# A change to a kernel

A Trainium2 kernel in raw Bass. Each change is traced through the code before it is run; then its result is given, and at the end why.

## The inputs

From the reference program:

~~~python
kernel_name = 'mk_seq_preln_d1_jaxref_r8_32d78f'
~~~

The reference program's inputs, by name, type and shape:

~~~text
L0_attn_inputs: float32 [8, 512, 128]
L0_attn_ln1_g: float32 [128]
L0_attn_ln1_b: float32 [128]
L0_attn_Wq: float32 [128, 16, 8]
L0_attn_Wk: float32 [128, 16, 8]
L0_attn_Wv: float32 [128, 16, 8]
L0_attn_Whq: float32 [16, 8, 32]
L0_attn_Whk: float32 [16, 8, 32]
L0_attn_Wo: float32 [16, 8, 128]
L0_attn_ln2_g: float32 [128]
L0_attn_ln2_b: float32 [128]
L0_attn_W1: float32 [128, 512]
L0_attn_b1: float32 [512]
L0_attn_W2: float32 [512, 128]
L0_attn_b2: float32 [128]
L0_ffn_wqkv: float32 [2, 128, 1536]
L0_ffn_q_scale: float32 [2, 64]
L0_ffn_k_scale: float32 [2, 64]
L0_ffn_wo: float32 [2, 512, 128]
L0_ffn_ln_g: float32 [2, 128]
L0_ffn_ln_b: float32 [2, 128]
L0_ffn_w1: float32 [2, 128, 682]
L0_ffn_b1: float32 [2, 682]
L0_ffn_w2: float32 [2, 341, 128]
L0_ffn_b2: float32 [2, 128]
~~~

## The kernel

This version passes the check below. Parts that the changes do not touch are left out, as marked.

~~~python
from contextlib import ExitStack
import numpy as np
import concourse.bass as bass
from concourse import mybir
ALU = mybir.AluOpType
ACT = mybir.ActivationFunctionType
AX = mybir.AxisListType
F32 = mybir.dt.float32
F16 = mybir.dt.float16
BF16 = mybir.dt.bfloat16
P = 128
B, S, D = 8, 512, 128
DEPTH = 2
TPB = S // P
NT = B * TPB
H, DH, NB = 16, 8, 32
MLP = 512
SHIFT = 64.0
UNITS = 8
SLOTS = 4 * UNITS
LEAD_SCORES = 1
LEAD_MAX = 12
LEAD_PREP = 49
TILE_SLOTS = 8
# ... lines 25 to 33 stand in the diff
def in_range(x, count):
    return x if 0 <= x < count else None
def every(n, period, count):
    return n // period if n % period == 0 and 0 <= n // period < count else None
def streams(n):
    return {
        "scores": in_range(n + LEAD_SCORES, B * SLOTS),
        "max": in_range(n + LEAD_MAX, B * SLOTS),
        "exp": in_range(n, B * SLOTS),
        "pv": every(n - 2, 2, B * 16),
        "out": every(n - UNITS, UNITS, B * 4),
        "heads_out": every(n - UNITS - 2, UNITS, B * 4),
        "shift": every(n + 3, UNITS, B * 4),
        "att_t": every(n - SLOTS - 6, SLOTS, B),
        "proj": every(n - SLOTS - 8, SLOTS, B),
        "stats": every(n - SLOTS - 9, SLOTS, B),
    }
def tile_at_step(n, step):
    return every(n + LEAD_PREP - step, TILE_SLOTS, NT)
def bench_uses(n):
    early, late = [], []
    for uses, step, x in ((early, "qkv", tile_at_step(n, 2)),
                          (early, "clk", tile_at_step(n, 4)),
                          (early, "clq", tile_at_step(n, 6)),
                          (early, "proj", every(n - SLOTS - 7, SLOTS, B)),
                          (late, "heads_out", every(n - UNITS - 1, UNITS, B * 4)),
                          (late, "shift", every(n + 4, UNITS, B * 4)),
                          (late, "att_t", every(n - SLOTS - 5, SLOTS, B)),
                          (late, "xn", tile_at_step(n, -8))):
        if x is not None:
            uses.append((step, x))
    return early, late
STACK_PARTS = ((1, 0), (0, 0), (1, 1), (0, 1))
BENCH_BANKS = 3
BENCH_ORDER, BENCH_BANK, BENCH_BEFORE, BENCH_LAST = {}, {}, {}, {}
# ... lines 69 to 75 stand in the diff
def over_slots(slot):
    for n in range(FIRST_SLOT, LAST_SLOT):
        slot(n)
def before(use):
    return BENCH_BEFORE[use]
def bank_of(use):
    return BENCH_BANK[use]
def build(nc, a, debug=None):
    with ExitStack() as ctx:
        a["semaphores"] = ctx
        def sb(name, shape, dt=F32, c=ctx):
            return c.enter_context(nc.sbuf_tensor(name, shape, dt))
        X = sb("X", [P, NT, D])
        Z = sb("Z", [P, NT, D])
        R1 = sb("R1", [P, NT])
        stats = sb("stats", [P, NT, 6])
        XT = sb("XT", [P, B, S])
        mlp_w = mlp_weights(nc, a, ctx)
        layer_w = early_layer_weights(nc, a, ctx)
        clustered_attention(nc, a, X, Z, XT, R1, stats, mlp_w, layer_w["early_loads"])
        late_layer_weights(nc, a, ctx, layer_w)
        layer_w["ident"] = mlp_w["ident"]
        local_layers(nc, a, X, XT, Z[:].rearrange("p (b t) d -> p b (t d)", b=B), layer_w)
def _np_of(dtype):
    return mybir.dt.np(dtype)
def layouts(inputs):
    i = {k: np.ascontiguousarray(v) for k, v in inputs.items()}
    eye = np.zeros((P, P), np.float32)
    eye[np.arange(P), np.arange(P)] = 1
    def hash_blocks(w):
        out = np.zeros((H, DH, H, NB), np.float32)
        for h in range(H):
            out[h, :, h, :] = w[h]
        return out.reshape(P, H * NB)
    a = {
        "x": i["L0_attn_inputs"], "ident": eye, "ident16": eye.astype(np.float16),
        "wq": i["L0_attn_Wq"].reshape(P, P), "wk": i["L0_attn_Wk"].reshape(P, P),
        "wv": i["L0_attn_Wv"].reshape(P, P),
        "wqT": np.ascontiguousarray(i["L0_attn_Wq"].reshape(P, P).T),
        "wkT": np.ascontiguousarray(i["L0_attn_Wk"].reshape(P, P).T),
        "whq": hash_blocks(i["L0_attn_Whq"]), "whk": hash_blocks(i["L0_attn_Whk"]),
        "wo": i["L0_attn_Wo"].reshape(P, P),
        "ln1_g": i["L0_attn_ln1_g"].reshape(P, 1), "ln1_b": i["L0_attn_ln1_b"].reshape(P, 1),
    }
    swap = np.r_[LD // 2:LD, 0:LD // 2]
    gains = np.stack([np.stack([g, g[:, swap]], 1) for g in (i["L0_ffn_q_scale"], i["L0_ffn_k_scale"])], 1)
    def chunks(v):
        out = np.zeros((DEPTH, P, 2, len(HC)), np.float32)
        for side in range(2):
            for n, (c, m) in enumerate(HC):
                out[:, :m, side, n] = v[:, side * HID + c:side * HID + c + m]
        return out.reshape(DEPTH, P, -1)
    a |= {
        "mlp_w1": i["L0_attn_W1"], "mlp_w2": i["L0_attn_W2"],
        "mlp_b1": np.ascontiguousarray(i["L0_attn_b1"].reshape(MLP // P, P).T),
        "ln2_g": i["L0_attn_ln2_g"].reshape(P, 1), "ln2_b": i["L0_attn_ln2_b"].reshape(P, 1),
        "mlp_b2_rows": np.ascontiguousarray(np.broadcast_to(i["L0_attn_b2"], (P, D))),
        "identb": eye.astype(_np_of(BF16)), "band": band_mask().astype(_np_of(BF16)),
        "mean_of": np.full((P, P), 1.0 / D, np.float32),
        "wqkv": i["L0_ffn_wqkv"], "lwo": i["L0_ffn_wo"], "rot": rotary_tables(),
        "gains": np.ascontiguousarray(np.broadcast_to(gains.reshape(DEPTH, 1, -1), (DEPTH, P, 4 * LD))),
        "fw1": i["L0_ffn_w1"], "fb1": chunks(i["L0_ffn_b1"]),
        "fln": np.ascontiguousarray(np.stack([i["L0_ffn_ln_g"], i["L0_ffn_ln_b"]], 2)),
        "fb2": i["L0_ffn_b2"].reshape(DEPTH, P, 1), "fw2": i["L0_ffn_w2"],
    }
    return a
def mlp_weights(nc, a, ctx):
    def sb(name, shape):
        return ctx.enter_context(nc.sbuf_tensor("mlp_" + name, shape, F32))
    w = {"ident": sb("ident", [P, P]), "w1": sb("w1", [P, MLP]), "w2": sb("w2", [P, MLP // P, D]),
         "b1": sb("b1", [P, MLP // P]), "ln2": sb("ln2", [P, 2]), "b2_rows": sb("b2_rows", [P, D])}
    w["loads"] = [(w["ident"][:], a["ident"]), (w["w1"][:], a["mlp_w1"]),
                  (w["w2"][:], a["mlp_w2"].rearrange("(c p) d -> p c d", p=P)), (w["b1"][:], a["mlp_b1"]),
                  (w["ln2"][:, 0:1], a["ln2_g"]), (w["ln2"][:, 1:2], a["ln2_b"]),
                  (w["b2_rows"][:], a["mlp_b2_rows"])]
    return w
def early_layer_weights(nc, a, ctx):
# ... lines 153 to 175 left out
def clustered_attention(nc, a, X, Z, XT, R1, stats, weights, early_loads):
    mlp_loads = weights["loads"]
    with ExitStack() as ctx:
# ... lines 179 to 207 left out
        prob = sb("prob", [P, 4, 4, S])
        heads_raw = sb("heads_raw", [P, S])
        inv_sum = sb("inv_sum", [P, TPB, 4])
        att_tok = sb("att_tok", [P, TPB, H, DH])
        att_T = sb("att_T", [P, S])
        scores_ps = ps("scores_ps", [P, 2, S])
        max_ps = ps("max_ps", [P, 2, S])
        heads_ps = ps("heads_ps", [P, S])
        bench_ps = ps("bench", [P, BENCH_BANKS, S])
        in_stats = sb("in_stats", [P, NT, 6])
        moments = sb("in_moments", [P, NT, 2])
        dev, r0, var1 = sb("in_dev", [P, NT]), sb("in_r0", [P, NT]), sb("in_var1", [P, NT])
        dev1, minus_mean = sb("in_dev1", [P, NT]), sb("in_minus_mean", [P, NT])
        eps = sb("in_eps", [P, 2])
        loads = [(ident[:], a["ident"]), (ident16[:], a["ident16"]),
                 (w_qkv[:, 0, :], a["wq"]), (w_qkv[:, 1, :], a["wk"]), (w_qkv[:, 2, :], a["wv"]),
                 (w_qT[:, 0, :], a["wqT"]), (w_qT[:, 1, :], a["wkT"]),
                 (w_hash[:, 0, :], a["whq"]), (w_hash[:, 1, :], a["whk"]),
                 (w_o[:], a["wo"]), (ln1[:, 0:1], a["ln1_g"]), (ln1[:, 1:2], a["ln1_b"])] + mlp_loads
        loaded = [sem(f"in_loaded{b}") for b in range(B)]
        stats_done, moments_done, eps_set = sem("in_stats_done"), sem("in_moments_done"), sem("in_eps_set")
        dev_done, dev1_done = sem("in_dev_done"), sem("in_dev1_done")
        r0_done, r0_sq_done, var1_done = sem("in_r0_done"), sem("in_r0_sq_done"), sem("in_var1_done")
        r1_done, minus_mean_done = sem("in_r1_done"), sem("in_minus_mean_done")
        first_z_made, z_made = sem("first_z_made"), sem("z_made")
        w_loaded, folded, w_cl_made = sem("w_loaded"), sem("folded"), sem("w_cl_made")
        cleared, constants_set = sem("cleared"), sem("constants_set")
        bench_filled = sem("bench_filled")
        proj_added = sem("proj_added")
        xn_made = sem("xn_made")
        xnT_made = sem("xnT_made")
        qkv_made = sem("qkv_made")
        cl_max_made = [sem(f"cl_max_made{side}") for side in range(2)]
        cl_sub_made = [sem(f"cl_sub_made{side}") for side in range(2)]
        cl_exp_made = [sem(f"cl_exp_made{side}") for side in range(2)]
        cl_half_made = [sem(f"cl_half_made{side}") for side in range(2)]
        cl_quarter_made = [sem(f"cl_quarter_made{side}") for side in range(2)]
        cl_sum_made = [sem(f"cl_sum_made{side}") for side in range(2)]
        cl_inv_made = [sem(f"cl_inv_made{side}") for side in range(2)]
        cl_share_made = [sem(f"cl_share_made{side}") for side in range(2)]
        hi_made = [sem(f"hi_made{side}") for side in range(2)]
        lo_made = [sem(f"lo_made{side}") for side in range(2)]
        v_made = sem("v_made")
        stack_made = {(side, half): sem(f"stack_made_{side}{half}") for side, half in STACK_PARTS}
        max_scored = sem("max_scored")
        max_made = sem("max_made")
        shift_made = sem("shift_made")
        shift_row_made = sem("shift_row_made")
        shift_placed = sem("shift_placed")
        mlp_ident, w1, w2, b1, ln2, b2_rows = (weights[x] for x in ("ident", "w1", "w2", "b1", "ln2", "b2_rows"))
        room = stack[:, 0].rearrange("p s h q -> p (s h q)").bitcast(F32)
        hid = room[:, 0:2 * MC * S].rearrange("p (a c q) -> p a c q", a=2, c=MC)
        y, yT, base, w = (room[:, 2 * MC * S + i * 2 * S:2 * MC * S + (i + 1) * 2 * S].rearrange(
            "p (a q) -> p a q", a=2) for i in range(4))
        y, base, w = (x.rearrange("p a (t d) -> p a t d", t=TPB) for x in (y, base, w))
        mlp_eps, power = sb("mlp_eps", [P, 2, TPB]), sb("mlp_power", [P, TPB])
        in_moments = sb("mlp_in_moments", [P, NT, 2])
        in_var, in_inv, in_shift = (sb("mlp_in_" + x, [P, NT]) for x in ("var", "inv", "shift"))
        out_stats, out_moments = sb("mlp_out_stats", [P, 2, TPB, 6]), sb("mlp_out_moments", [P, 2, TPB, 2])
        out_var, out_inv, out_shift = (sb("mlp_out_" + x, [P, 2, TPB]) for x in ("var", "inv", "shift"))
        early_loaded = sem("early_loaded")
        powers_set, tok_stats_done = sem("powers_set"), sem("tok_stats_done")
        in_moments_done, in_var_done, in_inv_done, in_shift_done = (
            sem("mlp_in_" + x) for x in ("moments", "var", "inv", "shift"))
        y_made, turned, yT_made = sem("mlp_y_made"), sem("mlp_turned"), sem("mlp_yT_made")
        h_filled, h_made = sem("mlp_h_filled"), sem("mlp_h_made")
        o_filled, added = sem("mlp_o_filled"), sem("mlp_added")
        base_half, base_made = sem("mlp_base_half"), sem("mlp_base_made")
        out_stats_done, out_moments_done, out_var_done, out_inv_done, out_shift_done = (
            sem("mlp_out_" + x) for x in ("stats", "moments", "var", "inv", "shift"))
        w_made, out_turned, XT_made = sem("mlp_w_made"), sem("mlp_out_turned"), sem("mlp_XT_made")
        def tiles(buf, b):
            return buf[:, b * TPB:(b + 1) * TPB, :]
        def batch_or_none(b):
            return b if 0 <= b < B else None
        def mlp_at(n):
            return (n - MLP_SLOT) // MLP_STEPS - 1, (n - MLP_SLOT) % MLP_STEPS
        def run(slot):
# ... lines 286 to 294 stand in the diff
        heads_moved = sem("heads_moved")
        inv_made = sem("inv_made")
        att_made = sem("att_made")
        att_T_made = sem("att_T_made")
        block = ctx.enter_context(nc.Block())
        def pairs(ap):
            return ap.rearrange("p (a e) n -> p a e n", e=2)
        def in_stack(side, features, at, width, copies):
            runs = [[width, copies], [1, width]] if copies > 1 else [[1, width]]
            return bass.AP(stack_tok[:].tensor, side * H * P + (96 if features else 0) + at,
                           [[2 * H * P, P], [2 * P, H // 2], [32 if features else P + 32, 2]] + runs)
        def inverse_of(side):
            return cl_inv[:, side, :].unsqueeze(2).to_broadcast([P, H, NB])
        def features_of(x, side):
            return pairs(qkv[:, x % 2, side].rearrange("p (h f) -> p h f", f=DH))
        def share_of(x, side):
            return cl[:, x % 2, side].rearrange("p (h n) -> p h n", n=NB)
        def skipped(side):
            return TPB if side == 0 else 0
        @block.tensor
        def _(pe):
            pe.wait_ge(w_loaded, 16 * len(loads))
            for i in range(2):
                nc.tensor.matmul(max_ps[:, i, :], w_qT[:, i, :], w_hash[:, i, :],
                                 start=True, stop=True).then_inc(folded, 1)
            def bench_is_free(use):
                if before(use) is not None:
                    bench_is_read(before(use))
            def bench_is_read(use):
                step, x = use
                if step == "xn":
                    pe.wait_ge(xnT_made, x + 1)
                elif step == "qkv":
                    pe.wait_ge(qkv_made, x + 1)
                elif step in ("clq", "clk"):
                    pe.wait_ge(cl_sub_made[step == "clk"], x + 1)
                elif step == "heads_out":
                    pe.wait_ge(att_made, x + 1)
                elif step == "att_t":
                    pe.wait_ge(att_T_made, x + 1)
                elif step == "proj":
                    pe.wait_ge(proj_added, x + 1)
                elif step == "shift":
                    pe.wait_ge(shift_row_made, x + 1)
            def make_scores(u):
                par, g, kt, pr = u // SLOTS % 2, u // UNITS % 4, u % UNITS // 2, u % 2
                if u % UNITS == 0:
                    pe.wait_ge(shift_placed, 32 * (u // UNITS + 1))
                if u > 0:
                    pe.wait_ge(exp_made, u)
                for i in range(2):
                    h = 4 * g + 2 * pr + i
                    mm = nc.tensor.matmul(scores_ps[:, i, :], stack[:, par, 1, h, kt * P:(kt + 1) * P],
                                          stack[:, par, 0, h, :], start=True, stop=True)
                mm.then_inc(scored, 1)
            def make_max_scores(u):
                b, g, w = u // SLOTS, u // UNITS % 4, u % UNITS
                pair, qt, last = 2 * g + w % 2, w // 2, b * TPB + TPB - 1
                if g == 0 and w == 0:
                    pe.wait_ge(stack_made[1, 0], 16 * (last + 1))
                    pe.wait_ge(stack_made[0, 0], 16 * last)
                elif g == 0 and qt == 3:
                    pe.wait_ge(stack_made[0, 0], 16 * (last + 1))
                elif g == 2 and w == 0:
                    pe.wait_ge(stack_made[1, 1], 16 * (last + 1))
                    pe.wait_ge(stack_made[0, 1], 16 * (last + 1))
                if u > 0:
                    pe.wait_ge(max_made, u)
                for e in range(2):
                    rows = slice(FEATURES[e], FEATURES[e] + 3 * DH)
                    mm = nc.tensor.matmul(max_ps[:, e, :], stack[rows, b % 2, 0, 2 * pair + e, qt * P:(qt + 1) * P],
                                          stack[rows, b % 2, 1, 2 * pair + e, :], start=True, stop=True)
                mm.then_inc(max_scored, 1)
            def weight_values(c):
                par, g, kt = c // 16 % 2, c // 4 % 4, c % 4
                pe.wait_ge(exp_made, 2 * c + 2)
                if kt == 0:
                    if c // 4 > 0:
                        pe.wait_ge(heads_moved, c // 4)
                    if g == 0:
                        pe.wait_ge(v_made, TPB * (c // 16 + 1))
                for j in range(4):
                    mm = nc.tensor.matmul(heads_ps[32 * j:32 * j + 32, :],
                                          v_pad[:, par, kt, 4 * g + j, :],
                                          prob[:, c % 4, j, :],
                                          start=(kt == 0), stop=(kt == 3))
                mm.then_inc(pv_made, 1)
            def fill_bench(use):
                bench = bench_ps[:, bank_of(use), :]
                bench16 = bench.bitcast(F16)
                bench_is_free(use)
                step, x = use
                if step == "xn":
                    pe.wait_ge(xn_made, x + 1)
                    mm = nc.tensor.transpose(bench[:, 0:P], xn[:, x % 2, :], ident[:])
                elif step == "qkv":
                    pe.wait_ge(xnT_made, x + 1)
                    if x == 0:
                        pe.wait_ge(w_cl_made, 1)
                    mm = nc.tensor.matmul(bench[:, 0:3 * D], xnT[:, x % 2, :],
                                          w_qkv[:].rearrange("p a b -> p (a b)"), start=True, stop=True)
                elif step in ("clq", "clk"):
                    if x == 0:
                        pe.wait_ge(w_cl_made, 1)
                    mm = nc.tensor.matmul(bench, xnT[:, x % 2, :], w_cl[:, step == "clk", :],
                                          start=True, stop=True)
                elif step == "heads_out":
                    pe.wait_ge(heads_moved, x + 1)
                    for qt in range(TPB):
                        mm = nc.tensor.transpose(bench[:, qt * P:(qt + 1) * P],
                                                 heads_raw[:, qt * P:(qt + 1) * P], ident[:])
                elif step == "att_t":
                    pe.wait_ge(att_made, 4 * (x + 1))
                    for qt in range(TPB):
                        mm = nc.tensor.transpose(bench[:, qt * P:(qt + 1) * P],
                                                 att_tok[:, qt].rearrange("p h f -> p (h f)"), ident[:])
                elif step == "proj":
                    pe.wait_ge(att_T_made, x + 1)
                    for qt in range(TPB):
                        mm = nc.tensor.matmul(bench[:, qt * D:(qt + 1) * D],
                                              att_T[:, qt * P:(qt + 1) * P], w_o[:],
                                              start=True, stop=True)
                elif step == "shift":
                    pe.wait_ge(shift_made, x + 1)
                    for qt in range(TPB):
                        mm = nc.tensor.transpose(bench16[0:4, qt * P:(qt + 1) * P],
                                                 shift_tok[:, qt], ident16[:])
                mm.then_inc(bench_filled, 1)
            def slot(n):
                s, (early, late) = streams(n), bench_uses(n)
                if s["max"] is not None:
                    make_max_scores(s["max"])
                for use in early:
                    fill_bench(use)
                if s["pv"] is not None:
                    weight_values(s["pv"])
                if s["scores"] is not None:
                    make_scores(s["scores"])
                for use in late:
                    fill_bench(use)
            def turn_input(b):
# ... lines 436 to 443 stand in the diff
                    mm = nc.tensor.transpose(bench_ps[:, 2, i * P:(i + 1) * P], y[:, b % 2, i, :], mlp_ident[:])
# ... lines 445 to 457 stand in the diff
                nc.tensor.matmul(h_bank(b, c), w1[:, c * P:(c + 1) * P], yT[:, b % 2, :],
# ... lines 459 to 470 stand in the diff
                    for c in range(MC):
                        mm = nc.tensor.matmul(o_bank(b)[:, i * D:(i + 1) * D],
                                              hid[:, b % 2, c, i * P:(i + 1) * P], w2[:, c, :],
                                              start=(c == 0), stop=(c == MC - 1))
                mm.then_inc(o_filled, 1)
# ... lines 476 to 482 stand in the diff
                    mm = nc.tensor.transpose(bench_ps[:, 1, i * P:(i + 1) * P], w[:, b % 2, i, :], mlp_ident[:])
                mm.then_inc(out_turned, 1)
            def mlp_slot(n):
                m, k = mlp_at(n)
                if k == 0 and batch_or_none(m + 1) is not None:
                    turn_input(m + 1)
                if k == 0 and batch_or_none(m - 3) is not None:
                    turn_output(m - 3)
                if 1 <= k <= MC and batch_or_none(m) is not None:
                    first_product(m, k - 1)
                if k > MC and batch_or_none(m - 1) is not None:
                    second_product(m - 1, k - MC - 1)
            def both(n):
                if n < LAST_SLOT:
                    slot(n)
                mlp_slot(n)
            run(both)
        @block.vector
        def _(dve):
            nc.vector.memset(eps[:, 0:1], 1e-5)
            nc.vector.memset(eps[:, 1:2], 1e-6).then_inc(eps_set, 1)
            for b in range(B):
                dve.wait_ge(loaded[b], 16)
                for t in range(b * TPB, (b + 1) * TPB):
                    nc.vector.bn_stats(in_stats[:, t, :], X[:, t, :]).then_inc(stats_done, 1)
                    if t:
                        dve.wait_ge(stats_done, t)
                        nc.vector.bn_aggr(moments[:, t - 1, :], in_stats[:, t - 1, :])
            dve.wait_ge(stats_done, NT)
            nc.vector.bn_aggr(moments[:, NT - 1, :], in_stats[:, NT - 1, :]).then_inc(moments_done, 1)
            dve.wait_ge(moments_done, 1)
            dve.wait_ge(dev_done, 1)
            nc.vector.reciprocal(r0[:], dev[:]).then_inc(r0_done, 1)
            dve.wait_ge(r0_done, 1)
            nc.vector.tensor_tensor(var1[:], r0[:], r0[:], ALU.mult).then_inc(r0_sq_done, 1)
            dve.wait_ge(r0_sq_done, 1)
            nc.vector.tensor_tensor(var1[:], var1[:], moments[:, :, 1], ALU.mult).then_inc(var1_done, 1)
            nc.vector.scalar_tensor_tensor(out=minus_mean[:], in0=moments[:, :, 0], scalar=-1.0, in1=r0[:],
                                           op0=ALU.mult, op1=ALU.mult).then_inc(minus_mean_done, 1)
            for t in range(TPB):
                ins = nc.vector.tensor_scalar(Z[:, t, :], X[:, t, :], moments[:, t, 0:1], r0[:, t:t + 1],
                                              ALU.subtract, ALU.mult)
            ins.then_inc(first_z_made, 1)
            dve.wait_ge(dev1_done, 1)
            nc.vector.reciprocal(R1[:], dev1[:]).then_inc(r1_done, 1)
            def filled(step, x):
                dve.wait_ge(bench_filled, BENCH_ORDER[(step, x)] + 1)
                return bench_ps[:, bank_of((step, x)), :]
            def cluster_max(x, side):
                scores = filled(("clq", "clk")[side], x).rearrange("p (h n) -> p h n", n=NB)
                nc.vector.tensor_reduce(cl_max[:, x % 2, side, :], scores, AX.X,
                                        ALU.max).then_inc(cl_max_made[side], 1)
            def cluster_subtract(x, side):
                scores = filled(("clq", "clk")[side], x).rearrange("p (h n) -> p h n", n=NB)
                dve.wait_ge(cl_max_made[side], x + 1)
                if x >= 2:
                    dve.wait_ge(lo_made[side], x - 1)
                nc.vector.tensor_tensor(
                    cl[:, x % 2, side].rearrange("p (h n) -> p h n", n=NB), scores,
                    cl_max[:, x % 2, side, :].unsqueeze(2).to_broadcast([P, H, NB]),
                    ALU.subtract).then_inc(cl_sub_made[side], 1)
            def invert_sum(x, side):
                dve.wait_ge(cl_sum_made[side], x + 1)
                if x >= 1:
                    dve.wait_ge(cl_share_made[side], x)
                nc.vector.reciprocal(cl_inv[:, side, :], cl_sum[:, side, :]).then_inc(cl_inv_made[side], 1)
            def cluster_sum(x, side):
                dve.wait_ge(cl_quarter_made[side], x + 1 - skipped(side))
                nc.vector.tensor_reduce(cl_sum[:, side, :], cl_quarter[:, side], AX.X,
                                        ALU.add).then_inc(cl_sum_made[side], 1)
                invert_sum(x, side)
            def whole_query_chain(x):
                share = share_of(x, 0)
                dve.wait_ge(cl_exp_made[0], x + 1)
                nc.vector.tensor_reduce(cl_sum[:, 0, :], cl[:, x % 2, 0].rearrange("p (h n) -> p h n", n=NB), AX.X,
                                        ALU.add).then_inc(cl_sum_made[0], 1)
                invert_sum(x, 0)
                dve.wait_ge(cl_inv_made[0], x + 1)
                nc.vector.tensor_tensor(share, share, inverse_of(0), ALU.mult).then_inc(cl_share_made[0], 1)
                if x >= 1:
                    dve.wait_ge(stack_made[0, 0], 16 * x)
                    dve.wait_ge(stack_made[0, 1], 16 * x)
                else:
                    dve.wait_ge(constants_set, 1)
                feat = features_of(x, 0)
                dve.wait_ge(qkv_made, x + 1)
                for copy in range(2):
                    nc.vector.tensor_copy(in_stack(0, 1, copy * DH, DH, 1), feat)
                dve.wait_ge(cl_share_made[0], x + 1)
                for copy in range(2):
                    ins = nc.vector.tensor_copy(in_stack(0, 0, copy * NB, NB, 1), pairs(share))
                ins.then_inc(hi_made[0], 1)
                dve.wait_ge(hi_made[0], x + 1)
                nc.vector.tensor_tensor(in_stack(0, 1, 2 * DH, DH, 1), feat, in_stack(0, 1, DH, DH, 1), ALU.subtract)
                nc.vector.tensor_tensor(in_stack(0, 0, 2 * NB, NB, 1), pairs(share), in_stack(0, 0, NB, NB, 1),
                                        ALU.subtract).then_inc(lo_made[0], 1)
            def heads_out(x):
                v = filled("heads_out", x).rearrange("p (q j f) -> p q j f", q=TPB, j=4)
                nc.vector.reciprocal(inv_sum[:], v[:, :, :, DH]).then_inc(inv_made, 1)
                dve.wait_ge(inv_made, x + 1)
                if x % 4 == 0 and x // 4 > 0:
                    dve.wait_ge(att_T_made, x // 4)
                nc.vector.tensor_tensor(att_tok[:, :, 4 * (x % 4):4 * (x % 4) + 4, :],
                                        v[:, :, :, 0:DH],
                                        inv_sum[:].unsqueeze(3).to_broadcast([P, TPB, 4, DH]),
                                        ALU.mult).then_inc(att_made, 1)
            def add_projection(x):
                zz = Z[:, x * TPB:(x + 1) * TPB, :]
                nc.vector.tensor_tensor(zz, filled("proj", x).rearrange("p (t d) -> p t d", d=D), zz,
                                        ALU.add).then_inc(proj_added, 1)
            def token_stats(x):
                dve.wait_ge(proj_added, x + 1)
                for t in range(x * TPB, (x + 1) * TPB):
                    nc.vector.bn_stats(stats[:, t, :], Z[:, t, :]).then_inc(tok_stats_done, 1)
                dve.wait_ge(tok_stats_done, (x + 1) * TPB)
                for t in range(x * TPB, (x + 1) * TPB):
                    nc.vector.bn_aggr(in_moments[:, t, :], stats[:, t, :]).then_inc(in_moments_done, 1)
            def input_shift(b):
                at = slice(b * TPB, (b + 1) * TPB)
                dve.wait_ge(in_inv_done, b + 1)
                nc.vector.scalar_tensor_tensor(out=in_shift[:, at], in0=in_moments[:, at, 0], scalar=-1.0,
                                               in1=in_inv[:, at], op0=ALU.mult, op1=ALU.mult
                                               ).then_inc(in_shift_done, 1)
            def add_second(b):
                par = b % 2
                dve.wait_ge(o_filled, 2 * (b + 1))
                dve.wait_ge(base_made, b + 1)
                nc.vector.tensor_tensor(tiles(X, b), o_bank(b).rearrange("p (t d) -> p t d", d=D),
                                        base[:, par], ALU.add).then_inc(added, 1)
                dve.wait_ge(added, b + 1)
                for i in range(TPB):
                    nc.vector.bn_stats(out_stats[:, par, i], X[:, b * TPB + i, :]).then_inc(out_stats_done, 1)
                dve.wait_ge(out_stats_done, (b + 1) * TPB)
                if b - 1 > 0:
                    dve.wait_ge(out_var_done, b - 1)
                for i in range(TPB):
                    nc.vector.bn_aggr(out_moments[:, par, i], out_stats[:, par, i]).then_inc(out_moments_done, 1)
            def output_shift(b):
                par = b % 2
                dve.wait_ge(out_inv_done, b + 1)
                if b - 1 > 0:
                    dve.wait_ge(w_made, b - 1)
                nc.vector.scalar_tensor_tensor(out=out_shift[:, par], in0=out_moments[:, par, :, 0], scalar=-1.0,
                                               in1=out_inv[:, par], op0=ALU.mult, op1=ALU.mult
# ... lines 627 to 635 stand in the diff
                    add_second(m - 1)
            def row_maxima(u):
                w, grp = u % UNITS, u // UNITS
                dve.wait_ge(max_scored, u + 1)
                nc.vector.tensor_reduce(row_max[:, grp % 2, w // 2, :, w % 2], max_ps[:], AX.X,
                                        ALU.max).then_inc(max_made, 1)
            def slot(n):
                s = streams(n)
                for step, task, side in ((5, cluster_max, 1), (6, cluster_subtract, 1), (7, cluster_max, 0),
                                         (8, cluster_subtract, 0), (9, cluster_sum, 1), (11, cluster_sum, 0)):
                    x = tile_at_step(n, step)
                    if x is not None and task == cluster_sum and side == 0 and x < TPB:
                        whole_query_chain(x)
                    elif x is not None:
                        task(x, side)
                if s["heads_out"] is not None:
                    heads_out(s["heads_out"])
                if s["proj"] is not None:
                    add_projection(s["proj"])
                if s["stats"] is not None:
                    token_stats(s["stats"])
                if s["max"] is not None:
                    row_maxima(s["max"])
            def both(n):
                if n < LAST_SLOT:
                    slot(n)
                mlp_slot(n)
            run(both)
        @block.scalar
        def _(act):
            act.wait_ge(eps_set, 1)
            act.wait_ge(moments_done, 1)
            nc.scalar.activation(dev[:], moments[:, :, 1], ACT.Sqrt, bias=eps[:, 0:1]).then_inc(dev_done, 1)
            act.wait_ge(w_loaded, 16 * len(loads))
            nc.scalar.activation(w_qkv[:, 0, :], w_qkv[:, 0, :], ACT.Copy, scale=LOGIT_SCALE * float(DH) ** -0.5)
            act.wait_ge(var1_done, 1)
            nc.scalar.activation(dev1[:], var1[:], ACT.Sqrt, bias=eps[:, 1:2]).then_inc(dev1_done, 1)
            act.wait_ge(folded, 2)
            for i in range(2):
                ins = nc.scalar.activation(w_cl[:, i, :], max_ps[:, i, :], ACT.Copy)
            ins.then_inc(w_cl_made, 1)
            act.wait_ge(minus_mean_done, 1)
            def standardise(t):
                nc.scalar.activation(Z[:, t, :], X[:, t, :], ACT.Identity, bias=minus_mean[:, t:t + 1],
                                     scale=r0[:, t:t + 1]).then_inc(z_made, 1)
            def filled(step, x):
                act.wait_ge(bench_filled, BENCH_ORDER[(step, x)] + 1)
                return bench_ps[:, bank_of((step, x)), :]
            def exponentiate(u):
                c, pr = u // 2, u % 2
                act.wait_ge(scored, u + 1)
                if c >= 4:
                    act.wait_ge(pv_made, c - 3)
                nc.scalar.activation(prob[:, c % 4, 2 * pr:2 * pr + 2, :], scores_ps[:],
                                     ACT.Exp, scale=1.0 / LOGIT_SCALE).then_inc(exp_made, 1)
            def turn_input(x):
                nc.scalar.activation(xnT[:, x % 2, :], filled("xn", x)[:, 0:P], ACT.Identity,
                                     bias=ln1[:, 1:2], scale=ln1[:, 0:1]).then_inc(xnT_made, 1)
            def take_qkv(x):
                bench = filled("qkv", x)
                if x >= 2:
                    act.wait_ge(v_made, x - 1)
                    act.wait_ge(lo_made[0], x - 1)
                    act.wait_ge(lo_made[1], x - 1)
                nc.scalar.activation(qkv[:, x % 2].rearrange("p a b -> p (a b)"), bench[:, 0:3 * D],
                                     ACT.Copy).then_inc(qkv_made, 1)
            def shift_tokens(grp):
                act.wait_ge(max_made, UNITS * (grp + 1))
                if grp > 0:
                    act.wait_ge(shift_row_made, grp)
                nc.scalar.activation(shift_tok[:], row_max[:, grp % 2].rearrange("p q e j -> p q (e j)"), ACT.Copy,
                                     scale=1.0 / SHIFT).then_inc(shift_made, 1)
            def shift_rows(x):
                bench = filled("shift", x)
                if x > 0:
                    act.wait_ge(shift_placed, 32 * x)
                nc.scalar.activation(shift_row[:], bench.bitcast(F16)[0:4, 0:S], ACT.Copy).then_inc(shift_row_made, 1)
# ... lines 713 to 716 left out
            def slot(n):
# ... lines 718 to 727 left out
                if s["out"] is not None:
# ... lines 729 to 732 left out
                    nc.scalar.activation(heads_raw[:], heads_ps[:], ACT.Copy).then_inc(heads_moved, 1)
# ... lines 734 to 741 left out
            def centre(b):
                act.wait_ge(in_shift_done, b + 1)
                if b == 0:
                    act.wait_ge(scored, (B - 1) * SLOTS)
                elif b - 1 > 0:
# ... lines 747 to 752 left out
            def take_yT(b):
                act.wait_ge(turned, b + 1)
                if b - 1 > 0:
                    act.wait_ge(h_filled, MC * (b - 1))
                nc.scalar.activation(yT[:, b % 2, :], bench_ps[:, 2, :], ACT.Identity, bias=ln2[:, 1:2],
                                     scale=ln2[:, 0:1]).then_inc(yT_made, 1)
            def hidden(b, c):
                act.wait_ge(h_filled, MC * b + c + 1)
                if b - 1 > 0:
                    act.wait_ge(o_filled, 2 * (b - 1))
                nc.scalar.activation(hid[:, b % 2, c, :], h_bank(b, c), ACT.Relu,
                                     bias=b1[:, c:c + 1]).then_inc(h_made, 1)
# ... lines 765 to 772 left out
            def take_turned(b):
# ... lines 774 to 776 left out
                nc.scalar.activation(XT[:, b, :], bench_ps[:, 1, :], ACT.Copy).then_inc(XT_made, 1)
            def mlp_slot(n):
                m, k = mlp_at(n)
                if k == 1 and batch_or_none(m + 1) is not None:
                    take_yT(m + 1)
                if 2 <= k < 2 + MC and batch_or_none(m) is not None:
                    hidden(m, k - 2)
                if k == MC and batch_or_none(m - 3) is not None:
                    take_turned(m - 3)
                if k == MLP_STEPS - 1 and batch_or_none(m + 2) is not None:
                    centre(m + 2)
                if k == MLP_STEPS - 1 and batch_or_none(m - 2) is not None:
# ... lines 789 to 795 left out
        def _(pool):
# ... lines 797 to 870 left out
            def add_base(b):
                if b == 0:
                    pool.wait_ge(scored, (B - 1) * SLOTS)
                elif b - 1 > 0:
                    pool.wait_ge(added, b - 1)
# ... lines 876 to 890 left out
            def mlp_slot(n):
                m, k = mlp_at(n)
                b = every(n - SLOTS - 10, SLOTS, B)
                if b is not None:
                    invert_input(b)
                if k == 2 and batch_or_none(m - 1) is not None:
                    add_base(m - 1)
                if k == MLP_STEPS - 1 and batch_or_none(m - 1) is not None:
# ... lines 899 to 905 left out
        def _(sp):
# ... lines 907 to 919 left out
            def turn_stack(x, side, half):
                b, t = x // TPB, x % TPB
                sp.wait_ge(lo_made[side], x + 1)
                if t == 0 and b >= 2:
                    sp.wait_ge(scored, SLOTS * (b - 2) + 16 * (half + 1))
# ... lines 925 to 952 left out
def local_layers(nc, a, X, XT, C, weights):
    tag = "la_"
    with ExitStack() as ctx:
# ... lines 956 to 1004 left out
        h_made = sem("h_made")
# ... lines 1006 to 1136 left out
        def _(pe):
# ... lines 1138 to 1154 left out
            def project(T, use):
                b, t = T // TPB, T % TPB
                if t == 0 and use == PROJ_Q:
                    pe.wait_ge(h_made, 2 * (b + 1))
# ... lines 1159 to 1240 left out
            def gated(f, i):
# ... lines 1242 to 1245 left out
                if f % B == 0:
# ... lines 1247 to 1249 left out
                    elif i == 1:
# ... lines 1251 to 1628 left out
        def _(pool):
# ... lines 1630 to 1662 left out
            def shift_tokens(b):
# ... lines 1664 to 1668 left out
                nc.gpsimd.tensor_copy(hT[0:64, b % 2, :], x[0:64, :]).then_inc(h_made, 1)
                pool.wait_ge(h_made, 2 * b + 1)
                nc.gpsimd.tensor_copy(hT[64:P, b % 2, 1:S], x[64:P, 0:S - 1]).then_inc(h_made, 1)
                pool.wait_ge(h_made, 2 * (b + 1))
# ... lines 1673 to 1721 left out
~~~

## The check

Each version is built for the chip and then run in the instruction-level simulator with its race detector on. The run must end, and the outputs must be finite and agree with the reference within bounds. A version can fail by a data race, a semaphore race, a deadlock, NaN or inf, wrong values, a read of memory that it has not written, or a refusal by the build. The simulator fills memory that was never written with NaN and refuses most reads of bytes that still belong to an earlier tile.

## Change 1, to the kernel above

~~~diff
--- before.py
+++ after.py
@@ -25,9 +25,9 @@
 FIRST_STEP, LAST_STEP = -10, 18
 FIRST_SLOT = FIRST_STEP - LEAD_PREP
 LAST_SLOT = B * SLOTS + 16
-MLP_SLOT = B * SLOTS - 17
+MLP_SLOT = B * SLOTS - 30
 MLP_STEPS = 7
-TWO_BANKS = MLP_SLOT - 3
+ONE_BANK = MLP_SLOT - 3
 MC = MLP // P
 LOGIT_SCALE = 10.0
 FEATURES = (96, 0)
@@ -69,7 +69,7 @@
 for _n in range(FIRST_SLOT, LAST_SLOT):
     for _u in (*bench_uses(_n)[0], *bench_uses(_n)[1]):
         BENCH_ORDER[_u] = len(BENCH_ORDER)
-        _banks = BENCH_BANKS if _n < TWO_BANKS else BENCH_BANKS - 1
+        _banks = BENCH_BANKS if _n < ONE_BANK else 1
         BENCH_BANK[_u] = BENCH_ORDER[_u] % _banks
         BENCH_BEFORE[_u] = BENCH_LAST.get(BENCH_BANK[_u])
         BENCH_LAST[BENCH_BANK[_u]] = _u
@@ -286,9 +286,11 @@
             for n in range(FIRST_SLOT, MLP_SLOT + MLP_STEPS * (B + 4)):
                 slot(n)
         def h_bank(b, c):
-            return max_ps[:, c % 2, :] if b < 3 or c < 2 else scores_ps[:, c % 2, :]
+            if b < 2:
+                return bench_ps[:, 1, :]
+            return max_ps[:, c % 2, :] if b == 2 or c < 2 else scores_ps[:, c % 2, :]
         def o_bank(b):
-            return bench_ps[:, 2, :] if b < 2 else bench_ps[:, 0, :] if b % 2 == 0 else heads_ps[:]
+            return bench_ps[:, 2, :] if b < 4 else heads_ps[:] if b % 2 == 0 else bench_ps[:, 0, :]
         scored = sem("scored")
         exp_made = sem("exp_made")
         pv_made = sem("pv_made")
@@ -436,8 +438,8 @@
                 pe.wait_ge(y_made, b + 1)
                 if b == 0:
                     bench_is_read(BENCH_LAST[2])
-                elif b in (3, 4):
-                    pe.wait_ge(added, b - 2)
+                elif 2 <= b < 6:
+                    pe.wait_ge(added, b - 1)
                 else:
                     pe.wait_ge(yT_made, b)
                 for i in range(TPB):
@@ -445,13 +447,15 @@
                 mm.then_inc(turned, 1)
             def first_product(b, c):
                 pe.wait_ge(yT_made, b + 1)
-                if b == 0 and c < 2:
+                if b == 0 and c == 0:
+                    bench_is_read(BENCH_LAST[1])
+                elif b < 2:
+                    pe.wait_ge(h_made, MC * b + c)
+                elif b == 2 and c < 2:
                     pe.wait_ge(max_made, B * SLOTS)
-                elif b < 3:
-                    pe.wait_ge(h_made, MC * b + c - 1)
                 elif b == 3 and c >= 2:
                     pe.wait_ge(exp_made, B * SLOTS)
-                elif b == 3:
+                elif b < 4:
                     pe.wait_ge(h_made, MC * b + c - 1)
                 else:
                     pe.wait_ge(h_made, MC * (b - 1) + c + 1)
@@ -459,12 +463,12 @@
                                  start=True, stop=True).then_inc(h_filled, 1)
             def second_product(b, half):
                 pe.wait_ge(h_made, MC * (b + 1))
-                if b < 2:
-                    pe.wait_ge(yT_made, b + 3)
-                elif b == 2:
+                if b < 4:
+                    pe.wait_ge(yT_made, b + 2)
+                elif b == 4:
+                    pe.wait_ge(heads_moved, B * 4)
+                elif b == 5:
                     bench_is_read(BENCH_LAST[0])
-                elif b == 3:
-                    pe.wait_ge(heads_moved, B * 4)
                 else:
                     pe.wait_ge(added, b - 1)
                 for i in (2 * half, 2 * half + 1):
@@ -476,7 +480,7 @@
             def turn_output(b):
                 pe.wait_ge(w_made, b + 1)
                 if b == 0:
-                    bench_is_read(BENCH_LAST[1])
+                    pe.wait_ge(h_made, 2 * MC)
                 else:
                     pe.wait_ge(XT_made, b)
                 for i in range(TPB):
@@ -627,9 +631,8 @@
                                                ).then_inc(out_shift_done, 1)
             def mlp_slot(n):
                 m, k = mlp_at(n)
-                b = every(n - SLOTS - 11, SLOTS, B)
-                if b is not None:
-                    input_shift(b)
+                if k == 1 and batch_or_none(m + 2) is not None:
+                    input_shift(m + 2)
                 if k == 1 and batch_or_none(m - 2) is not None:
                     output_shift(m - 2)
                 if k == MLP_STEPS - 1 and batch_or_none(m - 1) is not None:
~~~

### Trace

1. Diff, in order.
- Constants: MLP_SLOT goes from 239 to 226 (B*SLOTS = 256); TWO_BANKS = 236 becomes ONE_BANK = 223. MLP_STEPS stays 7 and MC is 4.
- Bench table: from slot 223 on, every bench use takes bank 0 instead of rotating over two banks.
- `h_bank`: b < 2 moves to bench bank 1; b == 2 uses max_ps; b >= 3 is unchanged.
- `o_bank`: b < 4 uses bench bank 2; b = 4, 6 use heads_ps; b = 5, 7 use bench bank 0.
- PE `turn_input`: b = 2..5 wait `added >= b - 1`; before, b = 3, 4 waited `added >= b - 2`.
- `first_product`: new guards on BENCH_LAST[1], h_made, max_made.
- `second_product`: b < 4 waits yT_made b + 2; b = 4 waits heads_moved 32; b = 5 waits BENCH_LAST[0].
- `turn_output(0)`: waits h_made 8.
- DVE `input_shift(b)` moves from slot 43 + 32b to k == 1 with m + 2 = b.

2. Bench table. Is bank 0 alone able to carry the uses from slot 223? They are heads_out 27 at 225, shift 29 at 228, att_t 6 at 229, proj 6 at 231, heads_out 28 at 233, shift 30 at 236, heads_out 29 at 241, shift 31 at 244, heads_out 30 at 249, heads_out 31 at 257, att_t 7 at 261, proj 7 at 263. The last xn, qkv, clk and clq uses fall at 191, 201, 203 and 205, so none are left.
Tightest pair: att_t 6 (slot 229, late) now waits shift_row_made 30. The shift 29 fill is at slot 228; its ACT read comes at slot 229 through `every(n + 3, ...)`, and exp 229 needs scored 230, given by the scores PE issues at slot 228. Proj 6 at 231 needs att_T_made 7, a wait it has anyway. Heads_out 28 at 233 needs proj_added 7, from DVE slot 232. Every reader depends on earlier PE work only. `BENCH_BEFORE` for heads_out 27 is the last use of bank 0, so the handover is guarded.

3. Banks 1 and 2 after slot 223. The last three uses before 223 are shift 28 (220), heads_out 26 (217) and shift 27 (212), which are consecutive in the rotation and hence in three different banks. `bench_is_read(BENCH_LAST[2])` and `bench_is_read(BENCH_LAST[1])` therefore cover the final reads of those banks.

4. Input shift. b = 0 is at slot 220 and b = 7 at 269, or 220 + 7b. Pool runs invert_input(b) at 42 + 32b: b = 6 at 234 against shift 262, b = 7 at 266 against 269. Does centre(b) still follow? ACT runs centre(b) at 225 + 7b, and it waits `in_shift_done, b + 1`. The in_shift columns are separate per batch. `dve.wait_ge(in_inv_done, b + 1)` closes the read of in_inv.

5. Earlier use of the stack room. centre(0) at slot 225 writes y in stack[:, 0]. It waits `scored, (B - 1) * SLOTS` = 224, so the scores of batch 6 (parity 0, u up to 223) are complete. Its max scores were issued earlier on PE, and the Trainium skill's TensorE page says matmuls complete in program order. Batch 7 has parity 1. No overlap.

6. PE program order of MLP steps. `mlp_at(n)` gives m = (n - 226) // 7 - 1.
- n = 226: m = -1, k = 0: turn_input(0), waits y_made 1 and bank 2 read.
- n = 233: m = 0, k = 0: turn_input(1), waits y_made 2 and yT_made 1; take_yT(0) is on ACT at 227. Fine.
- n = 234..237: m = 0, k = 1..4: first_product(0, 0..3). c = 0 waits bank 1; c = 1, 2, 3 wait h_made 1, 2, 3. ACT hidden(0, c) runs at 235..238 on h_filled c + 1. This makes progress.
- n = 240: m = 1, k = 0: turn_input(2).
- n = 241..244: first_product(1, c).
- n = 245, 246: m = 1, k = 5, 6: second_product(0, 0) and second_product(0, 1).
- n = 247: turn_input(3).
- n = 252, 253: second_product(1, ...).

7. Can turn_input(2) at n = 240 pass? With b = 2 it takes `elif 2 <= b < 6: pe.wait_ge(added, b - 1)`, that is `added >= 1`. The increment of `added` is in DVE add_second(b): add_second(0) starts with `dve.wait_ge(o_filled, 2 * (b + 1))` = 2. o_filled is raised by `mm.then_inc(o_filled, 1)` in second_product, once per half, and the first calls are second_product(0, 0) and (0, 1) at n = 245 and 246. These come after turn_input(2) in the same PE stream.
So PE waits for added 1, DVE (slot 246) waits for o_filled 2, and PE is what must raise it. No printed line raises either semaphore elsewhere.

8. Could the order be read wrongly? The removed code gives a check: second_product(0) waited `yT_made, b + 3` = 3, the read of turn_input(2), and turn_input(3) waited `added` 1. That fits the order T0 T1 T2 S0 T3 S1 derived above. The new waits suit T1 S0 T2 S1, where each second product sits one turn earlier, but the calls in PE `mlp_slot`, `turn_input(m + 1)` at k == 0 and `second_product(m - 1, k - MC - 1)` at k > MC, are unchanged. Line offsets between the hunks (+4 before and after) leave no hidden edit there. With b = 3 the same happens: added 2 at n = 247, while second_product(1) is at 252.

9. Does MLP_SLOT matter? No; in offsets, turn_input(2) is at 14 and second_product(0) at 19, 20, whatever the start. Sequencer waits hold the stream, so later PE instructions cannot go round this one; the only reorder the Trainium skill gives PE is of weight loads.

10. Remaining places, briefly. o_bank: b = 4 after heads_moved 32 (ACT slot 256, PE slot 273); b = 5 after proj_added 8; b = 6 waits added 5 and b = 7 waits added 6, each covering the same bank's previous read. turn_output(0) at 254 waits h_made 8, all reads of bench bank 1 by hidden(0) and hidden(1). h_bank for b = 2: max_ps after max_made 256 for c < 2, then h_made 8 + c - 1. These are consistent, but PE never reaches them.

11. Weighing. No race was found in the part that runs before PE slot 240: banks 1 and 2 are handed over with waits and the stack room is guarded. The circular wait at turn_input(2) holds on every schedule and is met first. The forecast is a deadlock, with PE waiting on `added >= 1` and DVE on `o_filled >= 2`.

Verdict before the run: it deadlocks (chance of passing: 2 in 100).

### Result

The version deadlocked.

~~~text
DeadlockException: Deadlock detected!
simulate(): machine quiescent with 33 timeline(s) still parked — deadlock:
  core 0 I-3044: parked on SemWait { wait: SyncWait { sync_type: semaphore, id: 173, ant_name: Some("mlp_added"), wait_mode: sem_ge_imm, wait_value: Some(1), wait_reg: None }, receive_overhead_ns: 29 }
  core 0 I-5091: parked on SemWait { wait: SyncWait { sync_type: semaphore, id: 155, ant_name: Some("max_scored"), wait_mode: sem_ge_imm, wait_value: Some(254), wait_reg: None }, receive_overhead_ns: 7 }
[cut]
~~~

## Trying a fix

Step 7 found it: `mlp_added` at 1 is PE's wait in `turn_input(2)`. `max_scored` at 254 parks DVE in slot 241, before `add_second(0)`, since PE stopped at 240. The message is cut. The repair needs bank 2's real order: T0 T1 T2 S0 T3 S1 T4 S2 T5 S3 T6 T7.

~~~diff
--- before.py
+++ after.py
@@ -439,6 +439,6 @@
                 if b == 0:
                     bench_is_read(BENCH_LAST[2])
-                elif 2 <= b < 6:
-                    pe.wait_ge(added, b - 1)
+                elif 3 <= b < 7:
+                    pe.wait_ge(added, b - 2)
                 else:
                     pe.wait_ge(yT_made, b)
@@ -465,5 +465,5 @@
                 pe.wait_ge(h_made, MC * (b + 1))
                 if b < 4:
-                    pe.wait_ge(yT_made, b + 2)
+                    pe.wait_ge(yT_made, b + 3)
                 elif b == 4:
                     pe.wait_ge(heads_moved, B * 4)
~~~

Turns 3 to 6 now wait for the add that read products 0 to 3, and those products wait for the read of turns 2 to 5. Turn 2 needs only `yT_made` 2, and turn 7 needs 7. Each awaited read depends on earlier PE work. The remaining risk lies in left-out ACT and Pool waits, now overlapping attention, and in the single-bank bench rotation; their printed neighbours look consistent, so a pass is likely. Chance of passing: 86 in 100.

The patched version passed the check.

The run confirms that PE now passes `turn_input(2)` and that the build and simulator find no further fault; the patched version was not run on a chip. The patch cures the fault and gives up no part of the change: bank 2 still serves turns and products, and the one-bank table and the moved `input_shift` stay. The two hunks ran together only, so the second is argued from the code, not proven. No further printed place needs mending.

## Why change 1 failed

The rule, from the code: a wait must not need an increment that stands later in its own stream. Before the change `turn_input(3)` and `turn_input(4)` waited `added, b - 2`, and `second_product(0)` and `second_product(1)` waited `yT_made, b + 3`, which matches the order of the calls. A chip would hang too; the Trainium skill's page on debugging hangs lists unsatisfiable semaphore waits as a cause.

The trace in hindsight. The forecast of a deadlock was right, and steps 6 and 7 decided it. The place where DVE stops was wrong: step 7's "DVE (slot 246) waits for o_filled 2" and step 11's "DVE on `o_filled >= 2`" are false, because DVE stops earlier, in `row_maxima(253)`. The PE wait and the cycle through it stand. Step 1 is also wrong that bank 0 replaces a rotation over two banks from slot 223 on: from slot 223 to 235 the old table still rotated over three banks.

The second hunk matters for b = 3. With the old count, `second_product(3)` waits only `yT_made >= 5`, the read of turn 4, and no wait that PE passes after `turn_input(5)` covers `take_yT(5)`, so it could overwrite bank 2 while ACT still reads turn 5 (not run). For b = 0, 1 and 2 the old value would do no harm, because an earlier PE wait covers the read. `first_product(1, 1)` waits `h_made >= 5`, which ACT raises after `take_yT(2)`. `first_product(2, 2)` waits `h_made >= 9`, which ACT raises after `take_yT(3)`. The heads_out 31 fill at PE slot 257 waits `heads_moved >= 32`, which ACT raises in slot 256, after `take_yT(4)` in slot 255.

The ACT part of step 2's shift handover rests partly on the left-out lines of the ACT `slot`. The patched version keeps the one-bank table and the moved `input_shift`, which settles the doubts of steps 2 to 5 in the simulator.

To carry over. When a reuse wait is retargeted in a software-pipelined stream, list that engine's calls in slot order and check that the awaited increment needs no call later in the same stream; then check the partner wait on the shared bank against the same order.
